# A change to a kernel

A Trainium2 kernel in raw Bass. Each change is traced through the code before it is run; then its result is given, and at the end why.

## The inputs

The reference program's inputs, by name, type and shape:

~~~text
x: float32 [4, 256, 256]
ctx_512: float32 [4, 256, 64]
L0_attn_Wq: float32 [256, 256]
L0_attn_bq: float32 [256]
L0_attn_Bq: float32 [16, 256]
L0_attn_Aq: float32 [256, 16]
L0_attn_Wk: float32 [256, 256]
L0_attn_bk: float32 [256]
L0_attn_Bk: float32 [16, 256]
L0_attn_Ak: float32 [256, 16]
L0_attn_Wv: float32 [256, 256]
L0_attn_bv: float32 [256]
L0_attn_Bv: float32 [16, 256]
L0_attn_Av: float32 [256, 16]
L0_attn_Wo: float32 [256, 256]
L0_attn_bo: float32 [256]
L0_attn_Bo: float32 [16, 256]
L0_attn_Ao: float32 [256, 16]
L0_xattn_Wq: float32 [2048, 256]
L0_xattn_w_kc_q: float32 [16, 128, 192]
L0_xattn_w_kc_kv: float32 [16, 128, 64]
L0_xattn_W_qr: float32 [16, 192, 64]
L0_xattn_W_kr: float32 [16, 64, 64]
L0_xattn_Wo: float32 [256, 2048]
L0_ffn_w_gate: float32 [1024, 256]
L0_ffn_w_up: float32 [1024, 256]
L0_ffn_w_down: float32 [256, 1024]
L0_ffn_ln_weight: float32 [1024]
L1_attn_qkv_w: float32 [768, 256]
L1_attn_qkv_b: float32 [768]
L1_attn_out_w: float32 [256, 256]
L1_attn_out_b: float32 [256]
L1_attn_alibi_slopes: float32 [16]
L1_ffn_gate_w: float32 [8, 256]
L1_ffn_w1: float32 [8, 128, 256]
L1_ffn_w2: float32 [8, 256, 128]
L1_ffn_w3: float32 [8, 128, 256]
L1_ffn_ws1: float32 [128, 256]
L1_ffn_ws2: float32 [256, 128]
L1_ffn_ws3: float32 [128, 256]
~~~

## The kernel

This version passes the check below. Parts that the changes do not touch are left out, as marked.

~~~python
from contextlib import ExitStack
import numpy as np
import concourse.bass as bass
from concourse import mybir
F32 = mybir.dt.float32
BF16 = mybir.dt.bfloat16
U32 = mybir.dt.uint32
ALU = mybir.AluOpType
ACT = mybir.ActivationFunctionType
AX = mybir.AxisListType
P = 128
BATCH, SEQ, DIM = 4, 256, 256
CTX = 64
TOK = BATCH * SEQ
TT = TOK // P
DT = DIM // P
QT = SEQ // P
BANK = 512
HALF = TOK // BANK
# ... lines 20 to 32 left out
        self.sem = sem
# ... lines 34 to 40 left out
        self.nc, self.ctx, self.io = nc, ctx, io
# ... lines 42 to 44 left out
    def counter(self, name):
        if name not in self.counters:
            self.counters[name] = Signal(self.ctx.enter_context(self.nc.semaphore(name)))
        return self.counters[name]
def load_stage(c):
    nc, io = c.nc, c.io
    c.ps = c.ctx.enter_context(nc.psum_tensor("ps", [P, 8, BANK], F32))
    c.x = c.sbuf("x", [P, TT, DIM])
    c.xnT = c.sbuf("xnT", [P, DT, TOK])
    c.ident = c.sbuf("ident", [P, P])
    c.identb = c.sbuf("identb", [P, P], BF16)
    c.qs = c.sbuf("qs", [P, ITEMS, 4, SEQ], BF16)
    c.ks = c.sbuf("ks", [P, ITEMS, 4, SEQ], BF16)
# ... lines 58 to 65 left out
            sp.dma_start(c.ident[:, :], io["ident"]).then_inc(const_in.sem, 16)
# ... lines 67 to 139 left out
    nc, io = c.nc, c.io
# ... lines 141 to 144 left out
    loaded, prod, fold = c.counter("lora_in"), c.counter("lora_prod"), c.counter("lora_fold")
# ... lines 146 to 170 left out
    for k, part in enumerate(((0, 0, 0, 1, 1, 2), (0, 1, 2, 0, 1, 0))[w]):
        sp.dma_start(dst[:, k], parts[:, part, :]).then_inc(stored.sem, 16)
def qkv_stage(c, st, name, wq, wk, wv, bias_io, scr_q, scr_k):
    nc, io = c.nc, c.io
    v = st.enter_context(nc.sbuf_tensor(f"{name}_v", [P, TT, DIM], F32))
    with ExitStack() as tmp:
# ... lines 177 to 186 left out
        with nc.Block() as block:
# ... lines 188 to 199 left out
            def _(pool):
                for g, (w, ot, half) in enumerate(groups):
                    cols = slice(half * BANK, (half + 1) * BANK)
# ... lines 203 to 258 left out
def attention_stage(c, name, hd, shared_k, scale, v, scr_q, scr_k, av_all, alibi=False):
    nc, io = c.nc, c.io
    rows = TERMS * hd
# ... lines 262 to 268 left out
    ST0, AV0, OUT0, EX0 = 2 * ITEMS, ITEMS, 1, 2
    with ExitStack() as st:
        def sb(n, shape, dt=F32):
            return st.enter_context(nc.sbuf_tensor(f"{name}_{n}", shape, dt))
        qs = c.qs
        ks = c.ks[:, :, 0:NK, :]
        vs = sb("vs", [P, ITEMS, QT, NK, SCOLS])
        pt = sb("pt", [P, 2, QT, 4 * SEQ])
        one8 = sb("one8", [P, 4 * QT])
        nm = sb("nm", [P, ITEMS, 4 * QT])
        nms = sb("nms", [P, ITEMS, 2, 4 * QT], BF16)
        mT = sb("mT", [MAXR, ITEMS, P], BF16)
# ... lines 281 to 290 left out
        m_in = [c.counter(f"at_m{i}") for i in range(ITEMS)]
        v_in = c.counter("at_v_in")
        s_done, mx_done = c.counter("at_s"), c.counter("at_mx")
# ... lines 294 to 310 left out
        with nc.Block() as block:
# ... lines 312 to 356 left out
            def _(dve):
# ... lines 358 to 378 left out
                def maximum(it, i, hh):
                    n = it * ITEMS + i
                    dve.wait_ge(s_done.sem, s_done.at(4 * n + hh + 1))
                    dve.tensor_reduce(nm[:, i, QT * hh:QT * hh + QT],
                                      c.ps[:, hh % 2, :].rearrange("p (t k) -> p t k", t=QT),
                                      AX.X, ALU.max, negate=True).then_inc(mx_done.sem, 1)
                def outputs(it, i):
                    n = it * ITEMS + i
                    dve.wait_ge(av_done.sem, av_done.at(AV0 + n + 1))
                    dve.tensor_scalar(av_all[:, i % per_seq, bass.ds(seq_of(it, i) * SEQ, SEQ)],
                                      c.ps[:, 6, 0:SEQ], 1.0, None, ALU.mult).then_inc(out_done.sem, 1)
                def body(it, last):
                    for i in range(ITEMS):
                        for hh in range(4):
                            ahead(maximum, it, i + LAG, last, hh)
                        outputs(it, i)
# ... lines 395 to 400 left out
            def _(act):
                def max_rows(it, i):
                    n = it * ITEMS + i
                    act.wait_ge(tr_done.sem, tr_done.at(n + 1))
                    act.activation(mT[:, i, :], c.ps[0:MAXR, 7, 0:P], ACT.Copy)\
                        .then_inc(mt_done.sem, 1)
                    act.wait_ge(mt_done.sem, mt_done.at(n + 1))
                    act.dma_start(qs[s_rows:P, i, :, :], mT[:, i, :]).then_inc(m_in[i].sem, 16)
                def exponentials(it, i, kt):
                    n = it * ITEMS + i
                    act.wait_ge(av_done.sem, av_done.at(AV0 + n - 1))
                    act.wait_ge(st_done.sem, st_done.at(ST0 + 2 * n + kt + 1))
                    act.activation(pt[:, i % 2, kt, :],
                                   c.ps[:, 2 + 2 * kt:4 + 2 * kt, :].rearrange("p b n -> p (b n)"),
                                   ACT.Exp, scale=scale).then_inc(exp_done.sem, 1)
                def body(it, last):
                    for i in range(ITEMS):
                        ahead(exponentials, it, i + 1, last, 0)
                        ahead(max_rows, it, i + TLAG, last)
                        ahead(exponentials, it, i + 1, last, 1)
# ... lines 421 to 426 left out
            def _(pe):
                def is_first(it, i):
                    return isinstance(it, int) and it == 0 and i == 0
                def scores(it, i, hh):
                    n = it * ITEMS + i
                    kh = 0 if shared_k else hh
                    if hh == 0:
                        pe.wait_ge(in_q[i].sem, in_q[i].at((it + 1) * 32))
                    if not is_first(it, i) or hh > 1:
                        pe.wait_ge(mx_done.sem, mx_done.at(4 * n + hh - 1))
                    if alibi:
                        pe.matmul(c.ps[:, hh % 2, :], c.identb[:, :], maskb[:, 0, :],
                                  start=True, stop=False)
                    for qt in range(QT):
                        mm = pe.matmul(c.ps[:, hh % 2, qt * SEQ:(qt + 1) * SEQ],
                                       qs[0:s_rows, i, hh, qt * P:(qt + 1) * P], ks[0:s_rows, i, kh, :],
                                       start=not alibi, stop=not alibi or qt == QT - 1)
                    mm.then_inc(s_done.sem, 1)
                def max_transpose(it, i):
                    n = it * ITEMS + i
                    if not is_first(it, i):
                        pe.wait_ge(mt_done.sem, mt_done.at(n))
                    pe.wait_ge(nl_done.sem, nl_done.at(n + 1))
                    pe.matmul(c.ps[0:MAXR, 7, 0:P], nms[:, i, :, :].rearrange("p a b -> p (a b)"),
                              c.identb[:, :], start=True, stop=True).then_inc(tr_done.sem, 1)
                def scores_t(it, i, kt):
                    n = it * ITEMS + i
                    if kt == 0:
                        pe.wait_ge(m_in[i].sem, m_in[i].at((it + 1) * 16))
                    pe.wait_ge(exp_done.sem, exp_done.at(EX0 + 2 * n - 1 + kt))
                    for hh in range(0, 4, 2):
                        bank = 2 + 2 * kt + hh // 2
                        if alibi:
                            pe.matmul(c.ps[:, bank, :], c.identb[:, :], maskb[:, 1 + kt, :],
                                      start=True, stop=False)
                        if shared_k:
                            mm = pe.matmul(c.ps[:, bank, :], ks[:, i, 0, kt * P:(kt + 1) * P],
                                           qs[:, i, hh:hh + 2, :].rearrange("p h q -> p (h q)"),
                                           start=True, stop=True)
                        else:
                            for h in range(hh, hh + 2):
                                mm = pe.matmul(c.ps[:, bank, (h % 2) * SEQ:(h % 2 + 1) * SEQ],
                                               ks[:, i, h, kt * P:(kt + 1) * P], qs[:, i, h, :],
                                               start=not alibi, stop=not alibi or h % 2 == 1)
                    mm.then_inc(st_done.sem, 1)
                def product(it, i, kt):
                    n = it * ITEMS + i
                    if kt == 0:
                        pe.wait_ge(v_in.sem, v_in.at(n + 1))
                        pe.wait_ge(out_done.sem, out_done.at(OUT0 + n))
                    pe.wait_ge(exp_done.sem, exp_done.at(EX0 + 2 * n + kt + 1))
                    for hh in range(4):
                        mm = pe.matmul(c.ps[SCOLS * hh:SCOLS * (hh + 1), 6, 0:SEQ],
                                       vs[:, i, kt, 0 if shared_k else hh, :],
                                       pt[:, i % 2, kt, hh * SEQ:(hh + 1) * SEQ],
                                       start=(kt == 0), stop=(kt == QT - 1))
                    if kt == QT - 1:
                        mm.then_inc(av_done.sem, 1)
# ... lines 485 to 494 left out
                def body(it, last):
                    for i in range(ITEMS):
                        ahead(scores, it, i + LAG, last, 0)
                        ahead(scores_t, it, i + 1, last, 0)
                        ahead(scores, it, i + LAG, last, 1)
                        product(it, i, 0)
                        ahead(max_transpose, it, i + TLAG, last)
                        ahead(scores, it, i + LAG, last, 2)
                        product(it, i, 1)
                        ahead(scores, it, i + LAG, last, 3)
                        ahead(scores_t, it, i + 1, last, 1)
# ... lines 506 to 524 left out
def normalise_stage(c, st, name, groups, hd, av_all, wo, bias_io):
    nc, io = c.nc, c.io
    heads = 4 * groups
    nb = groups * P // BANK
    with ExitStack() as tmp:
        def sb(n, shape, dt=F32):
            return tmp.enter_context(nc.sbuf_tensor(f"{name}_{n}", shape, dt))
        rec = sb("rec", [P, TT, heads])
        on = sb("on", [P, TT, heads, hd])
# ... lines 534 to 543 left out
        with nc.Block() as block:
# ... lines 545 to 576 left out
            def _(dve):
# ... lines 578 to 583 left out
                for t in range(TT):
                    dve.wait_ge(tr_done.sem, tr_done.at(t + 1))
                    dve.reciprocal(rec[:, t, :], out_view(t)[:, :, hd:hd + 1].squeeze(2)).then_inc(rec_done.sem, 1)
# ... lines 587 to 599 left out
            if wo is not None:
                @block.sync
                def _(sp):
                    sp.dma_start(bo[:, :], io[bias_io][3:4, :].broadcast_to([P, DIM])).then_inc(bias_in.sem, 16)
                @block.gpsimd
                def _(pool):
                    pool.wait_ge(bias_in.sem, bias_in.at(16))
                    pool.tensor_tensor(c.x[:, :, :], c.x[:, :, :],
                                       bo[:, :].unsqueeze(1).broadcast_to([P, TT, DIM]), ALU.add)\
                        .then_inc(xb_done.sem, 1)
                @block.scalar
                def _(act):
                    for t in range(TT):
                        act.wait_ge(t2_done.sem, t2_done.at(t + 1))
                        act.activation(onT[:, :, t * P:(t + 1) * P],
                                       c.ps[:, 4 + t % 2, 0:DIM].rearrange("p (t n) -> p t n", t=DT),
                                       ACT.Copy).then_inc(onT_done.sem, 1)
        for s in (tr_done, rec_done, on_done, x_done):
            s.done(TT)
        if wo is not None:
# ... lines 620 to 623 left out
PAIRS = 8
HK, DCQ, R = 128, 192, 64
def context_stage(c, st):
    nc, io = c.nc, c.io
    kvr = st.enter_context(nc.sbuf_tensor("m_kvr", [P, TT, CTX], F32))
    kvT = st.enter_context(nc.sbuf_tensor("m_kvT", [P, TOK], F32))
    with ExitStack() as tmp:
        def sb(n, shape, dt=F32):
            return tmp.enter_context(nc.sbuf_tensor(f"mc_{n}", shape, dt))
        raw = sb("raw", [P, TT, CTX])
        rot = sb("rot", [P, TT, CTX])
        tab = sb("tab", [P, 2, QT, CTX])
        t1 = sb("t1", [P, TT, CTX])
        loaded, step, tr = c.counter("mc_in"), c.counter("mc_step"), c.counter("mc_tr")
        half = CTX // 2
        with nc.Block() as block:
            @block.sync
            def _(sp):
# ... lines 642 to 645 left out
                sp.dma_start(tab[:, :, :, :], io["rope_k"]).then_inc(loaded.sem, 16)
            @block.vector
            def _(dve):
                def by_seq(a):
                    return a.rearrange("p (b t) d -> p b (t d)", t=QT)
                def table(k):
                    return tab[:, k, :, :].rearrange("p t d -> p (t d)").unsqueeze(1)\
                        .broadcast_to([P, BATCH, QT * CTX])
                dve.memset(kvT[:, :], 0.0).then_inc(step.sem, 1)
                dve.wait_ge(loaded.sem, 64)
                dve.tensor_tensor(by_seq(t1[:, :, :]), by_seq(raw[:, :, :]), table(0), ALU.mult)\
                    .then_inc(step.sem, 1)
                dve.tensor_tensor(by_seq(rot[:, :, :]), by_seq(rot[:, :, :]), table(1), ALU.mult)\
                    .then_inc(step.sem, 1)
                dve.wait_ge(step.sem, 3)
                dve.tensor_tensor(kvr[:, :, :], t1[:, :, :], rot[:, :, :], ALU.add).then_inc(step.sem, 1)
                dve.wait_ge(tr.sem, 1)
                dve.tensor_copy(kvT[0:CTX, :], c.ps[0:CTX, 0:2, :].rearrange("p b n -> p (b n)"))\
# ... lines 664 to 666 left out
            def _(pe):
                pe.wait_ge(step.sem, 4)
                for t in range(TT):
                    mm = pe.transpose(c.ps[0:CTX, t // 4, (t % 4) * P:(t % 4 + 1) * P], kvr[:, t, :],
                                      c.ident[:, :])
                mm.then_inc(tr.sem, 1)
    return kvr, kvT
def mla_stages(c):
    nc, io = c.nc, c.io
    layer_norm(c, "ln2")
    with ExitStack() as st:
        kvr, kvT = context_stage(c, st)
        def sb(n, shape, dt=F32):
            return st.enter_context(nc.sbuf_tensor(f"m_{n}", shape, dt))
        ctxn = sb("ctxn", [P, PAIRS, TOK])
        nw = sb("nw", [P, PAIRS, DIM])
        with ExitStack() as tmp:
            mla_pairs(c, tmp, kvr, kvT, ctxn, nw)
        y_done, x_done = c.counter("mo_y"), c.counter("mo_x")
        with nc.Block() as block:
            @block.tensor
            def _(pe):
                for t in range(TT):
                    for p in range(PAIRS):
                        mm = pe.matmul(c.ps[:, t, 0:DIM], ctxn[:, p, t * P:(t + 1) * P], nw[:, p, :],
                                       start=(p == 0), stop=(p == PAIRS - 1))
                    mm.then_inc(y_done.sem, 1)
            @block.vector
            def _(dve):
                for t in range(TT):
                    dve.wait_ge(y_done.sem, t + 1)
                    dve.tensor_tensor(c.x[:, t, :], c.ps[:, t, 0:DIM], c.x[:, t, :], ALU.add)\
                        .then_inc(x_done.sem, 1)
                dve.wait_ge(x_done.sem, TT)
def mla_pairs(c, st, kvr, kvT, ctxn, nw):
    nc, io = c.nc, c.io
    def sb(n, shape, dt=F32):
        return st.enter_context(nc.sbuf_tensor(f"mp_{n}", shape, dt))
    wq2, wkq = sb("wq2", [P, 2, DIM]), sb("wkq", [P, 2, DCQ])
    wr = sb("wr", [P, 2, 3, 2 * R])
    wkr = sb("wkr", [P, 2 * R])
    wkv, wo = sb("wkv", [P, 2, CTX]), sb("wo", [P, 2, DIM])
    tab = sb("tab", [P, 2, 3, SEQ])
    mp = sb("mp", [P, DT, 2 * DCQ])
    qcs = sb("qcs", [P, HALF, 3, 2, BANK])
# ... lines 712 to 749 stand in the diff
                sp.dma_start(wq2[:, :, :], io["m_wq"][p]).then_inc(w_a.sem, 16)
                sp.dma_start(wkq[:, :, :], io["m_wkq"][p]).then_inc(w_a.sem, 16)
            def load_r(p):
                sp.dma_start(wr[:, :, :, :], io["m_wr"][p]).then_inc(w_r.sem, 16)
            def load_n(p):
                sp.dma_start(wkv[:, :, :], io["m_wkv"][p]).then_inc(w_n.sem, 16)
# ... lines 756 to 767 stand in the diff
                sp.wait_ge(n_done.sem, it * 1)
                load_n(bass.ds(it, 1))
                sp.wait_ge(stt.sem, it * 4)
                for h in range(2):
# ... lines 772 to 778 stand in the diff
                pool.memset(ks[m_row(h), h, :], 1.0).then_inc(prep.sem, 1)
# ... lines 780 to 953 stand in the diff
    wb = st.enter_context(nc.sbuf_tensor("f_wb", [P, 3, DT * FFN], BF16))
    mean = st.enter_context(nc.sbuf_tensor("f_mean", [P, 3], F32))
    with ExitStack() as tmp:
        def sb(n, shape, dt=F32):
            return tmp.enter_context(nc.sbuf_tensor(f"fw_{n}", shape, dt))
        w = sb("w", [P, 3, DT * FFN])
        junk = sb("junk", [P, DT * FFN])
        asum, inv, ones = sb("asum", [P, 3]), sb("inv", [P, 3]), sb("ones", [P, P])
        w_in = [c.counter(f"fw_in{k}") for k in range(3)]
        summed, total, step, q = c.counter("fw_sum"), c.counter("fw_total"), c.counter("fw_step"), c.counter("fw_q")
        with nc.Block() as block:
            @block.sync
            def _(sp):
                for k in range(3):
                    sp.dma_start(w[:, k, :], io["f_w"][k]).then_inc(w_in[k].sem, 16)
            @block.scalar
            def _(act):
                for k in range(3):
                    act.wait_ge(w_in[k].sem, 16)
                    if k:
                        act.wait_ge(summed.sem, k)
                    act.activation(junk[:, :], w[:, k, :], ACT.Abs, accum_out=asum[:, k:k + 1])\
                        .then_inc(summed.sem, 1)
            @block.tensor
            def _(pe):
                pe.wait_ge(step.sem, 1)
                pe.wait_ge(summed.sem, 3)
                pe.matmul(c.ps[:, 0, 0:3], ones[:, :], asum[:, :], start=True, stop=True)\
                    .then_inc(total.sem, 1)
            @block.vector
            def _(dve):
                dve.memset(ones[:, :], 1.0).then_inc(step.sem, 1)
                dve.wait_ge(total.sem, 1)
                dve.tensor_scalar(mean[:, :], c.ps[:, 0, 0:3], 1.0 / (FFN * DIM), QUANT_EPS, ALU.mult, ALU.max)\
                    .then_inc(step.sem, 1)
                dve.wait_ge(step.sem, 2)
                dve.reciprocal(inv[:, :], mean[:, :]).then_inc(step.sem, 1)
                dve.wait_ge(step.sem, 3)
                for k in range(3):
                    dve.tensor_scalar(w[:, k, :], w[:, k, :], inv[:, k:k + 1], ROUND, ALU.mult, ALU.add)\
# ... lines 994 to 1003 left out
def quantise(dve, tile, scale, out, sig, first, n):
    dve.tensor_scalar(tile, tile, scale, INT8_MAX, ALU.mult, ALU.min).then_inc(sig.sem, 1)
# ... lines 1006 to 1009 left out
def ffn_stages(c):
    nc, io = c.nc, c.io
    with ExitStack() as st:
        wb, mean = ternary_weights(c, st)
        layer_norm(c, "ln3", want_t=False)
        def sb(n, shape, dt=F32):
            return st.enter_context(nc.sbuf_tensor(f"f_{n}", shape, dt))
# ... lines 1017 to 1019 left out
        xqT = sb("xqT", [P, DT, TOK], BF16)
        h = sb("h", [P, TT, FFN])
        sg = sb("sg", [P, 2, FFN])
        a_s, q_s, tr, ev = c.counter("f_a"), c.counter("f_q"), c.counter("f_tr"), c.counter("f_ev")
# ... lines 1024 to 1028 left out
        with nc.Block() as block:
            @block.vector
            def _(dve):
                dve.tensor_reduce(amax[:, :], c.xn[:, :, :], AX.X, ALU.max, apply_absolute_value=True)\
# ... lines 1033 to 1036 left out
                dve.reciprocal(qsc[:, :], amax[:, :]).then_inc(a_s.sem, 1)
                dve.wait_ge(a_s.sem, 3)
                dve.tensor_scalar(qsc[:, :], qsc[:, :], INT8_MAX, None, ALU.mult).then_inc(a_s.sem, 1)
                for k in range(2):
                    dve.tensor_scalar(deq[:, k, :], amax[:, :], mean[:, k:k + 1], 1.0 / INT8_MAX,
                                      ALU.mult, ALU.mult).then_inc(a_s.sem, 1)
# ... lines 1043 to 1045 left out
                for t in range(TT):
                    dve.wait_ge(silu.sem, t + 1)
                    b = 4 * (t % 2) + 2
                    dve.scalar_tensor_tensor(h[:, t, :], c.ps[:, b:b + 2, :].rearrange("p b n -> p (b n)"),
                                             deq[:, 1, t:t + 1], sg[:, t % 2, :], ALU.mult, ALU.mult)\
                        .then_inc(hd.sem, 1)
            @block.tensor
            def _(pe):
# ... lines 1054 to 1058 left out
                mm.then_inc(tr.sem, 1)
# ... lines 1060 to 1071 left out
            def _(act):
                act.wait_ge(tr.sem, 1)
                for dt in range(DT):
                    act.activation(xqT[:, dt, :], bank16(dt), ACT.Copy).then_inc(ev.sem, 1)
                for t in range(TT):
# ... lines 1077 to 1080 left out
                    act.activation(sg[:, t % 2, :], c.ps[:, b:b + 2, :].rearrange("p b n -> p (b n)"),
                                   ACT.Silu, scale=deq[:, 0, t:t + 1]).then_inc(silu.sem, 1)
        with ExitStack() as tmp:
            def sb2(n, shape, dt=F32):
                return tmp.enter_context(nc.sbuf_tensor(f"f2_{n}", shape, dt))
# ... lines 1086 to 1096 left out
            with nc.Block() as block:
                @block.sync
                def _(sp):
                    sp.dma_start(lnw[:, :], io["f_ln"].broadcast_to([P, FFN])).then_inc(lnw_in.sem, 16)
# ... lines 1101 to 1116 left out
                def _(dve):
# ... lines 1118 to 1121 left out
                    dve.reciprocal(rstd[:, :], rstd[:, :]).then_inc(r_s.sem, 1)
# ... lines 1123 to 1172 left out
def layer1_attentions(c, stages):
    nc, io = c.nc, c.io
    with ExitStack() as st:
        with ExitStack() as own:
# ... lines 1177 to 1187 left out
            av = own.enter_context(nc.sbuf_tensor("a1_av", [P, 4, TOK], F32))
# ... lines 1189 to 1193 left out
        with ExitStack() as own:
            v = own.enter_context(nc.sbuf_tensor("x1_v", [P, TT, CTX], F32))
            split_context(c, v)
            av = own.enter_context(nc.sbuf_tensor("x1_av", [P, 8, TOK], F32))
            attention_stage(c, "x1", 8, True, 8.0 ** -0.5, v, c.scr_xq, c.scr_xk, av)
            normalise_stage(c, own, "x1n", 8, 8, av, None, None)
def split_context(c, v):
    nc, io = c.nc, c.io
    with ExitStack() as tmp:
        def sb(n, shape, dt=F32):
            return tmp.enter_context(nc.sbuf_tensor(f"xs_{n}", shape, dt))
# ... lines 1205 to 1207 left out
        v_in, tr, k_s, qh, q_r, q_m, ql, stored, cleared = (
# ... lines 1209 to 1211 left out
        with nc.Block() as block:
# ... lines 1213 to 1222 left out
            def _(pool):
                for k, (tile, first) in enumerate(((c.qs[:, :, :, :], 0), (c.ks[:, :, 0:1, :], 0),
                                                   (c.qs[:, :, :, :], 96), (c.ks[:, :, 0:1, :], 96))):
                    rows = slice(0, 96) if first == 0 else slice(96, P - 2)
# ... lines 1227 to 1260 left out
def moe_stages(c):
    nc, io = c.nc, c.io
    layer_norm(c, "ln6")
    NX = EXPERTS + 1
    with ExitStack() as st:
        def sb(n, shape, dt=F32):
            return st.enter_context(nc.sbuf_tensor(f"x_{n}", shape, dt))
# ... lines 1268 to 1344 left out
        with nc.Block() as block:
# ... lines 1346 to 1356 left out
            def _(dve):
                dve.sem_inc(down.sem, D0)
                with dve.Fori(0, NX // BUF) as it:
                    for k in range(2 * BUF):
                        b, half = k // 2, k % 2
                        n = it * (2 * BUF) + k
                        cols = slice(half * BANK, (half + 1) * BANK)
# ... lines 1364 to 1385 left out
            def _(pool):
                with pool.Fori(0, NX // BUF) as it:
                    for k in range(2 * BUF):
                        b, half = k // 2, k % 2
                        n = it * (2 * BUF) + k
                        cols = slice(half * BANK, (half + 1) * BANK)
# ... lines 1392 to 1438 left out
def build_program(nc, io, out):
    with ExitStack() as ctx:
# ... lines 1441 to 1450 left out
        with ExitStack() as st:
            wT = lora_fold(c, st, None)
            v = qkv_stage(c, st, "a0", wT[:, 0], wT[:, 1], wT[:, 2], "L0_bias", c.scr_q, c.scr_k)
            av = st.enter_context(nc.sbuf_tensor("a0_av", [P, 4, TOK], F32))
# ... lines 1455 to 1465 left out
def _constants():
# ... lines 1467 to 1474 left out
    def rope(length, dim):
        inv = (np.float32(1.0) / np.float32(10000.0) ** (np.arange(0, dim, 2, dtype=np.float32) / np.float32(dim)))
# ... lines 1477 to 1481 left out
    rope_q = np.stack([np.concatenate([t.T, t.T]).reshape(3, P, SEQ) for t in (cos_q, sin_moved)])
# ... lines 1483 to 1486 left out
    return dict(ident=np.eye(P, dtype=np.float32), masks=masks, pos=pos,
                rope_q=rope_q.transpose(2, 0, 1, 3), rope_k=rope_k.transpose(2, 0, 1, 3))
def _columns(rows):
    return rows.reshape(len(rows), DT, P).transpose(2, 0, 1)
def _layout(inputs):
# ... lines 1492 to 1494 left out
    io = {
        "x": c(a["x"].reshape(TOK, DIM)),
        "ident": k["ident"], "masks": c(k["masks"]), "pos": c(k["pos"]),
        "L0_WT": np.stack([a[f"L0_attn_W{n}"].T for n in "qkvo"]),
        "L0_B": np.stack([a[f"L0_attn_B{n}"] for n in "qkvo"]),
        "L0_AT": np.stack([a[f"L0_attn_A{n}"].T for n in "qkvo"]),
# ... lines 1501 to 1505 left out
    wr = np.zeros((PAIRS, 2, 2 * DCQ, 2, R), np.float32)
    for h in range(2):
        for cs, moved in enumerate((wqr, np.roll(wqr, -(DCQ // 2), 1))):
            wr[:, cs, h * DCQ:(h + 1) * DCQ, h] = moved[h::2]
    wkr = np.zeros((PAIRS, P, 2, R), np.float32)
    for h in range(2):
        wkr[:, 0:CTX, h] = a["L0_xattn_W_kr"][h::2]
    pairs = lambda w, r: w.reshape(PAIRS, 2, P, r).transpose(0, 2, 1, 3)
# ... lines 1514 to 1542 left out
    io = {n: nc.dram_tensor(f"in_{n}", v.shape, mybir.dt.from_np(v.dtype), kind="ExternalInput").ap()
          for n, v in arrays.items()}
# ... lines 1545 to 1548 left out
~~~

## The check

Each version is built for the chip and then run in the instruction-level simulator with its race detector on. The run must end, and the outputs must be finite and agree with the reference within bounds. A version can fail by a data race, a semaphore race, a deadlock, NaN or inf, wrong values, a read of memory that it has not written, or a refusal by the build. The simulator fills memory that was never written with NaN and refuses most reads of bytes that still belong to an earlier tile.

## Change 1, to the kernel above

~~~diff
--- before.py
+++ after.py
@@ -712,38 +712,41 @@
     qa = sb("qa", [P, 2, TOK])
     ks = sb("ks", [P, 2, TOK])
     zero = sb("zero", [1, TOK])
-    nm = sb("nm", [P, 2, BATCH, QT])
-    MR = 2 * BATCH * QT
-    mT = sb("mT", [MR, P])
+    nm = sb("nm", [P, HALF, 2, BATCH // HALF, QT])
+    MR = 2 * BATCH // HALF * QT
+    mT = sb("mT", [MR, HALF, P])
     pt = sb("pt", [P, 2, 2, QT, SEQ])
     ones = sb("ones", [P, R])
-    cr, sm = sb("cr", [P, TOK]), sb("sm", [P, TOK])
-    lns = sb("lns", [P, TOK])
+    inv = sb("inv", [P, 2, SEQ])
     tab_in, prep = c.counter("mp_tab"), c.counter("mp_prep")
     w_a, w_k, w_r, w_n = (c.counter("mp_wa"), c.counter("mp_wk"), c.counter("mp_wr"), c.counter("mp_wn"))
     kr, k_ev = c.counter("mp_kr"), c.counter("mp_k_ev")
     a_done, mp_done = c.counter("mp_a"), c.counter("mp_mp")
     qb, rope, qr = c.counter("mp_qb"), c.counter("mp_rope"), c.counter("mp_qr")
-    q_ev, q_ev2, z_in, m_in = (c.counter("mp_q_ev"), c.counter("mp_q_ev2"), c.counter("mp_z_in"),
-                               c.counter("mp_m_in"))
+    q_ev, q_ev2, z_in = c.counter("mp_q_ev"), c.counter("mp_q_ev2"), c.counter("mp_z_in")
+    m_in = [c.counter(f"mp_m_in{half}") for half in range(HALF)]
     s_done, mx = c.counter("mp_s"), c.counter("mp_mx")
     tr, mt = c.counter("mp_tr"), c.counter("mp_mt")
     n_done, nw_done = c.counter("mp_n"), c.counter("mp_nw")
-    stt, ex, av, out = c.counter("mp_st"), c.counter("mp_ex"), c.counter("mp_av"), c.counter("mp_out")
-    ln_done, inv_done, cn = c.counter("mp_ln"), c.counter("mp_inv"), c.counter("mp_cn")
-    OUT0, CN0, Z0 = 1, 1, 1
+    stt, ex, av = c.counter("mp_st"), c.counter("mp_ex"), c.counter("mp_av")
+    inv_done, out = c.counter("mp_inv"), c.counter("mp_out")
+    OUT0, Z0 = 2, 1
     TILE_ORDER = (1, 0, 2)
     QB_BANKS = (2, 3, 0, 1)
+    S_BANKS = (0, 1, 0, 1, 2, 3, 0, 1)
     def rows(h):
         return slice(R * h, R * h + R)
     def m_row(h):
         return slice(R * (1 - h), R * (1 - h) + 1)
     def half_cols(half):
         return slice(half * BANK, (half + 1) * BANK)
+    def pairs(engine, body):
+        with engine.Fori(0, PAIRS - 1) as it:
+            body(it, False)
+        body(PAIRS - 1, True)
     with nc.Block() as block:
         @block.sync
         def _(sp):
-            sp.dma_start(tab[:, :, :, :], io["rope_q"]).then_inc(tab_in.sem, 16)
             def load_k(p):
                 sp.dma_start(wkr[:, :], io["m_wkr"][p]).then_inc(w_k.sem, 16)
             def load_a(p):
@@ -756,12 +759,13 @@
                 sp.dma_start(wo[:, :, :], io["m_wo"][p]).then_inc(w_n.sem, 16)
             load_k(0)
             load_a(0)
+            sp.dma_start(tab[:, :, :, :], io["rope_q"]).then_inc(tab_in.sem, 16)
             load_r(0)
             load_n(0)
             with sp.Fori(1, PAIRS) as it:
                 sp.wait_ge(kr.sem, it * 2)
                 load_k(bass.ds(it, 1))
-                sp.wait_ge(a_done.sem, it * 2)
+                sp.wait_ge(a_done.sem, it * 1)
                 load_a(bass.ds(it, 1))
                 sp.wait_ge(qr.sem, it * 2)
                 load_r(bass.ds(it, 1))
@@ -772,7 +776,7 @@
                     sp.dma_start(qa[m_row(h), h, :], zero[:, :]).then_inc(z_in.sem, 16)
         @block.gpsimd
         def _(pool):
-            for tile, value in ((qa[:, :, :], 0.0), (ks[:, :, :], 0.0), (ones[:, :], 1.0), (zero[:, :], 0.0)):
+            for tile, value in ((ks[:, :, :], 0.0), (qa[:, :, :], 0.0), (ones[:, :], 1.0), (zero[:, :], 0.0)):
                 pool.memset(tile, value).then_inc(prep.sem, 1)
             pool.wait_ge(prep.sem, 4)
             for h in range(2):
@@ -780,174 +784,229 @@
             pool.wait_ge(prep.sem, 6)
         @block.vector
         def _(dve):
+            def rotate(it, k):
+                half, tile = k // 3, TILE_ORDER[k % 3]
+                dve.wait_ge(qb.sem, it * 6 + (k + 1))
+                for cs in range(2):
+                    dve.tensor_tensor(
+                        qcs[:, half, tile, cs, :].rearrange("p (b q) -> p b q", q=SEQ),
+                        c.ps[:, QB_BANKS[k % 4], :].rearrange("p (b q) -> p b q", q=SEQ),
+                        tab[:, cs, tile, :].unsqueeze(1).broadcast_to([P, 2, SEQ]), ALU.mult)\
+                        .then_inc(rope.sem, 1)
+            def queries(it, half):
+                dve.wait_ge(qr.sem, it * 2 + (half + 1))
+                dve.tensor_copy(qa[rows(1), 1, half_cols(half)], c.ps[rows(1), 4 + half, :])\
+                    .then_inc(q_ev2.sem, 1)
+            def maximum(it, k):
+                b, h = k // 2, k % 2
+                dve.wait_ge(s_done.sem, it * 8 + (k + 1))
+                dve.tensor_reduce(nm[:, b // 2, h, b % 2, :],
+                                  c.ps[:, S_BANKS[k], :].rearrange("p (t k) -> p t k", t=QT),
+                                  AX.X, ALU.max, negate=True).then_inc(mx.sem, 1)
+            def outputs(it, b):
+                dve.wait_ge(av.sem, it * 4 + (b + 1))
+                cols = slice(b * SEQ, (b + 1) * SEQ)
+                dve.reciprocal(inv[:, b % 2, :], c.ps[:, 6 + b % 2, SEQ:2 * SEQ]).then_inc(inv_done.sem, 1)
+                dve.wait_ge(inv_done.sem, it * 4 + (b + 1))
+                dve.tensor_tensor(ctxn[:, bass.ds(it, 1), cols].squeeze(1), c.ps[:, 6 + b % 2, 0:SEQ],
+                                  inv[:, b % 2, :], ALU.mult).then_inc(out.sem, 1)
+            def body(it, last):
+                for k in range(5):
+                    rotate(it, k)
+                queries(it, 0)
+                rotate(it, 5)
+                for k in range(4):
+                    maximum(it, k)
+                queries(it, 1)
+                for k in range(4, 8):
+                    maximum(it, k)
+                dve.wait_ge(n_done.sem, it + 1)
+                dve.tensor_scalar(nw[:, bass.ds(it, 1), :].squeeze(1), c.ps[:, 5, 0:DIM], 1.0, None, ALU.mult)\
+                    .then_inc(nw_done.sem, 1)
+                for b in range(BATCH):
+                    outputs(it, b)
             dve.sem_inc(out.sem, OUT0)
-            dve.sem_inc(cn.sem, CN0)
             dve.sem_inc(z_in.sem, Z0)
             dve.wait_ge(tab_in.sem, 16)
             dve.wait_ge(prep.sem, 6)
-            with dve.Fori(0, PAIRS) as it:
-                dve.wait_ge(a_done.sem, it * 2 + 2)
-                dve.tensor_copy(mp[:, 1, :], c.ps[:, 1, 0:2 * DCQ]).then_inc(mp_done.sem, 1)
-                for k in range(6):
-                    half, tile = k // 3, TILE_ORDER[k % 3]
-                    dve.wait_ge(qb.sem, it * 6 + (k + 1))
-                    for cs in range(2):
-                        dve.tensor_tensor(
-                            qcs[:, half, tile, cs, :].rearrange("p (b q) -> p b q", q=SEQ),
-                            c.ps[:, QB_BANKS[k % 4], :].rearrange("p (b q) -> p b q", q=SEQ),
-                            tab[:, cs, tile, :].unsqueeze(1).broadcast_to([P, 2, SEQ]), ALU.mult)\
-                            .then_inc(rope.sem, 1)
-                for half in range(HALF):
-                    dve.wait_ge(qr.sem, it * 2 + (half + 1))
-                    dve.tensor_copy(qa[rows(1), 1, half_cols(half)], c.ps[rows(1), 4 + half, :])\
-                        .then_inc(q_ev2.sem, 1)
-                for k in range(8):
-                    dve.wait_ge(s_done.sem, it * 8 + (k + 1))
-                    dve.tensor_reduce(nm[:, k % 2, k // 2, :],
-                                      c.ps[:, k % 2, :].rearrange("p (t k) -> p t k", t=QT),
-                                      AX.X, ALU.max, negate=True).then_inc(mx.sem, 1)
-                dve.wait_ge(n_done.sem, it + 1)
-                dve.tensor_scalar(nw[:, bass.ds(it, 1), :].squeeze(1), c.ps[:, 5, 0:DIM], 1.0, None, ALU.mult)\
-                    .then_inc(nw_done.sem, 1)
-                dve.wait_ge(cn.sem, it + CN0)
-                for b in range(BATCH):
-                    dve.wait_ge(av.sem, it * 4 + (b + 1))
-                    dve.tensor_copy(cr[:, b * SEQ:(b + 1) * SEQ], c.ps[:, 6, 0:SEQ]).then_inc(out.sem, 1)
-                    dve.tensor_copy(sm[:, b * SEQ:(b + 1) * SEQ], c.ps[:, 6, SEQ:2 * SEQ]).then_inc(out.sem, 1)
-                dve.wait_ge(out.sem, it * 8 + (OUT0 + 8))
-                dve.wait_ge(inv_done.sem, it + 1)
-                dve.tensor_tensor(ctxn[:, bass.ds(it, 1), :].squeeze(1), cr[:, :], sm[:, :], ALU.mult)\
-                    .then_inc(cn.sem, 1)
+            pairs(dve, body)
         @block.scalar
         def _(act):
+            def keys(p):
+                for half in range(HALF):
+                    act.wait_ge(kr.sem, p * 2 + (half + 1))
+                    for h in range(2):
+                        act.activation(ks[rows(h), h, half_cols(half)], c.ps[rows(h), half, :], ACT.Copy)\
+                            .then_inc(k_ev.sem, 1)
+            def folded(p):
+                act.wait_ge(a_done.sem, p + 1)
+                act.activation(mp[:, :, :], c.ps[:, 0:2, 0:2 * DCQ], ACT.Copy).then_inc(mp_done.sem, 1)
+            def queries(it, half):
+                act.wait_ge(qr.sem, it * 2 + (half + 1))
+                act.activation(qa[rows(0), 0, half_cols(half)], c.ps[rows(0), 4 + half, :], ACT.Copy)\
+                    .then_inc(q_ev.sem, 1)
+            def max_rows(it, half):
+                act.wait_ge(tr.sem, it * 2 + (half + 1))
+                act.activation(mT[:, half, :], c.ps[0:MR, 7, 0:P], ACT.Copy).then_inc(mt.sem, 1)
+                act.wait_ge(mt.sem, it * 2 + (half + 1))
+                for h in range(2):
+                    act.dma_start(qa[m_row(h), h, half_cols(half)], mT[h * MR // 2:(h + 1) * MR // 2, half, :])\
+                        .then_inc(m_in[half].sem, 16)
+            def exponentials(it, b):
+                act.wait_ge(stt.sem, it * 4 + (b + 1))
+                if b >= 2:
+                    act.wait_ge(av.sem, it * 4 + (b - 1))
+                act.activation(pt[:, b % 2, :, :, :].rearrange("p h t q -> p (h t q)"),
+                               c.ps[:, 2 + 2 * (b % 2):4 + 2 * (b % 2), :].rearrange("p b n -> p (b n)"),
+                               ACT.Exp).then_inc(ex.sem, 1)
+            def body(it, last):
+                queries(it, 0)
+                queries(it, 1)
+                max_rows(it, 0)
+                exponentials(it, 0)
+                max_rows(it, 1)
+                exponentials(it, 1)
+                if not last:
+                    folded(it + 1)
+                exponentials(it, 2)
+                exponentials(it, 3)
+                if not last:
+                    keys(it + 1)
+            folded(0)
             act.wait_ge(prep.sem, 6)
-            with act.Fori(0, PAIRS) as it:
-                for half in range(HALF):
-                    act.wait_ge(kr.sem, it * 2 + (half + 1))
-                    for h in range(2):
-                        act.activation(ks[rows(h), h, half_cols(half)], c.ps[rows(h), 6 + half, :], ACT.Copy)\
-                            .then_inc(k_ev.sem, 1)
-                act.wait_ge(a_done.sem, it * 2 + 1)
-                act.activation(mp[:, 0, :], c.ps[:, 0, 0:2 * DCQ], ACT.Copy).then_inc(mp_done.sem, 1)
-                for half in range(HALF):
-                    act.wait_ge(qr.sem, it * 2 + (half + 1))
-                    act.activation(qa[rows(0), 0, half_cols(half)], c.ps[rows(0), 4 + half, :], ACT.Copy)\
-                        .then_inc(q_ev.sem, 1)
-                act.wait_ge(tr.sem, it + 1)
-                act.activation(mT[:, :], c.ps[0:MR, 7, 0:P], ACT.Copy).then_inc(mt.sem, 1)
-                act.wait_ge(mt.sem, it + 1)
-                for h in range(2):
-                    act.dma_start(qa[m_row(h), h, :], mT[h * MR // 2:(h + 1) * MR // 2, :]).then_inc(m_in.sem, 16)
-                for b in range(BATCH):
-                    act.wait_ge(stt.sem, it * 4 + (b + 1))
-                    if b >= 2:
-                        act.wait_ge(av.sem, it * 4 + (b - 1))
-                    act.activation(pt[:, b % 2, :, :, :].rearrange("p h t q -> p (h t q)"),
-                                   c.ps[:, 2 + 2 * (b % 2):4 + 2 * (b % 2), :].rearrange("p b n -> p (b n)"),
-                                   ACT.Exp).then_inc(ex.sem, 1)
-                act.wait_ge(out.sem, it * 8 + (OUT0 + 8))
-                act.activation(lns[:, :], sm[:, :], ACT.Ln).then_inc(ln_done.sem, 1)
-                act.wait_ge(ln_done.sem, it + 1)
-                act.activation(sm[:, :], lns[:, :], ACT.Exp, scale=-1.0).then_inc(inv_done.sem, 1)
+            keys(0)
+            pairs(act, body)
         @block.tensor
         def _(pe):
-            pe.wait_ge(prep.sem, 6)
-            with pe.Fori(0, PAIRS) as it:
-                pe.wait_ge(w_k.sem, it * 16 + 16)
-                pe.wait_ge(out.sem, it * 8 + OUT0)
+            def keys(p):
+                pe.wait_ge(w_k.sem, p * 16 + 16)
+                pe.wait_ge(mp_done.sem, p + 1)
                 for half in range(HALF):
-                    pe.matmul(c.ps[:, 6 + half, :], wkr[:, :], kvT[:, half_cols(half)],
+                    pe.matmul(c.ps[:, half, :], wkr[:, :], kvT[:, half_cols(half)],
                               start=True, stop=True).then_inc(kr.sem, 1)
-                pe.wait_ge(w_a.sem, it * 32 + 32)
+            def fold(p):
+                pe.wait_ge(w_a.sem, p * 32 + 32)
                 for dt in range(DT):
                     for h in range(2):
                         mm = pe.matmul(c.ps[:, dt, h * DCQ:(h + 1) * DCQ], wq2[:, h, dt * P:(dt + 1) * P],
                                        wkq[:, h, :], start=True, stop=True)
-                    mm.then_inc(a_done.sem, 1)
-                def packed(k):
-                    half, tile = k // 3, TILE_ORDER[k % 3]
-                    if k == 0:
-                        pe.wait_ge(mp_done.sem, it * 2 + 2)
-                    if k >= 4:
-                        pe.wait_ge(rope.sem, it * 12 + 2 * (k - 3))
-                    for dt in range(DT):
-                        mm = pe.matmul(c.ps[:, QB_BANKS[k % 4], :], mp[:, dt, tile * P:(tile + 1) * P],
-                                       c.xnT[:, dt, half_cols(half)], start=(dt == 0), stop=(dt == DT - 1))
-                    mm.then_inc(qb.sem, 1)
-                def scored_both(half):
-                    pe.wait_ge(rope.sem, it * 12 + (6 * half + 2))
-                    for cs in range(2):
-                        pe.matmul(c.ps[:, 4 + half, :], wr[:, cs, 1, :], qcs[:, half, 1, cs, :],
-                                  start=(cs == 0), stop=False, skip_group_check=True)
-                def scored_own(half):
-                    pe.wait_ge(rope.sem, it * 12 + (6 * half + 6))
-                    for cs in range(2):
-                        for h, tile in ((0, 0), (1, 2)):
-                            mm = pe.matmul(c.ps[rows(h), 4 + half, :], wr[:, cs, tile, rows(h)],
-                                           qcs[:, half, tile, cs, :], start=False, stop=(cs == 1),
-                                           skip_group_check=True)
-                    mm.then_inc(qr.sem, 1)
-                pe.wait_ge(w_r.sem, it * 16 + 16)
-                for k in range(4):
-                    packed(k)
-                scored_both(0)
-                packed(4)
-                scored_own(0)
-                packed(5)
-                scored_both(1)
-                scored_own(1)
-                pe.wait_ge(k_ev.sem, it * 4 + 4)
-                pe.wait_ge(q_ev.sem, it * 2 + 2)
-                pe.wait_ge(q_ev2.sem, it * 2 + 2)
-                pe.wait_ge(z_in.sem, it * 32 + Z0)
-                for k in range(8):
-                    b, h = k // 2, k % 2
-                    if k >= 2:
-                        pe.wait_ge(mx.sem, it * 8 + (k - 1))
-                    else:
-                        pe.wait_ge(rope.sem, it * 12 + 12)
-                    keys = ks[:, h, b * SEQ:(b + 1) * SEQ]
-                    for qt in range(QT):
-                        q0 = b * SEQ + qt * P
-                        mm = pe.matmul(c.ps[:, k % 2, qt * SEQ:(qt + 1) * SEQ], qa[:, h, q0:q0 + P], keys,
-                                       start=True, stop=True)
-                    mm.then_inc(s_done.sem, 1)
+                mm.then_inc(a_done.sem, 1)
+            def packed(it, k):
+                half, tile = k // 3, TILE_ORDER[k % 3]
+                if k == 0:
+                    pe.wait_ge(mp_done.sem, it + 1)
+                if k == 2:
+                    pe.wait_ge(k_ev.sem, it * 4 + 4)
+                if k >= 4:
+                    pe.wait_ge(rope.sem, it * 12 + 2 * (k - 3))
+                for dt in range(DT):
+                    mm = pe.matmul(c.ps[:, QB_BANKS[k % 4], :], mp[:, dt, tile * P:(tile + 1) * P],
+                                   c.xnT[:, dt, half_cols(half)], start=(dt == 0), stop=(dt == DT - 1))
+                mm.then_inc(qb.sem, 1)
+            def scored_both(it, half):
+                if half == 0:
+                    pe.wait_ge(w_r.sem, it * 16 + 16)
+                pe.wait_ge(rope.sem, it * 12 + (6 * half + 2))
+                for cs in range(2):
+                    pe.matmul(c.ps[:, 4 + half, :], wr[:, cs, 1, :], qcs[:, half, 1, cs, :],
+                              start=(cs == 0), stop=False, skip_group_check=True)
+            def scored_own(it, half):
+                pe.wait_ge(rope.sem, it * 12 + (6 * half + 6))
+                for cs in range(2):
+                    for h, tile in ((0, 0), (1, 2)):
+                        mm = pe.matmul(c.ps[rows(h), 4 + half, :], wr[:, cs, tile, rows(h)],
+                                       qcs[:, half, tile, cs, :], start=False, stop=(cs == 1),
+                                       skip_group_check=True)
+                mm.then_inc(qr.sem, 1)
+            def scores(it, k):
+                b, h = k // 2, k % 2
+                if k == 0:
+                    pe.wait_ge(rope.sem, it * 12 + 8)
+                    pe.wait_ge(z_in.sem, it * 32 + Z0)
+                if k % 4 == 0:
+                    pe.wait_ge(q_ev.sem, it * 2 + (k // 4 + 1))
+                    pe.wait_ge(q_ev2.sem, it * 2 + (k // 4 + 1))
+                if k in (2, 3):
+                    pe.wait_ge(mx.sem, it * 8 + (k - 1))
+                if k in (6, 7):
+                    pe.wait_ge(mx.sem, it * 8 + (k - 3))
+                for qt in range(QT):
+                    q0 = b * SEQ + qt * P
+                    mm = pe.matmul(c.ps[:, S_BANKS[k], qt * SEQ:(qt + 1) * SEQ], qa[:, h, q0:q0 + P],
+                                   ks[:, h, b * SEQ:(b + 1) * SEQ], start=True, stop=True)
+                mm.then_inc(s_done.sem, 1)
+            def max_transpose(it, half):
+                pe.wait_ge(mx.sem, it * 8 + 4 * (half + 1))
+                if half == 0:
+                    pe.wait_ge(out.sem, it * 4 + OUT0)
+                else:
+                    pe.wait_ge(mt.sem, it * 2 + 1)
+                pe.transpose(c.ps[0:MR, 7, 0:P], nm[:, half, :, :, :].rearrange("p h b t -> p (h b t)"),
+                             c.ident[:, :]).then_inc(tr.sem, 1)
+            def output_weight(it):
                 pe.wait_ge(w_n.sem, it * 32 + 32)
                 for h in range(2):
                     mm = pe.matmul(c.ps[rows(h), 5, 0:DIM], wkv[:, h, :], wo[:, h, :], start=True, stop=True)
                 mm.then_inc(n_done.sem, 1)
-                pe.wait_ge(mx.sem, it * 8 + 8)
-                pe.transpose(c.ps[0:MR, 7, 0:P], nm[:, :, :, :].rearrange("p h b t -> p (h b t)"),
-                             c.ident[:, :]).then_inc(tr.sem, 1)
-                pe.wait_ge(m_in.sem, it * 32 + 32)
-                def scores_t(b):
-                    if b == 1:
-                        pe.wait_ge(nw_done.sem, it + 1)
-                    if b >= 2:
-                        pe.wait_ge(ex.sem, it * 4 + (b - 1))
-                    for h in range(2):
-                        bank = 2 + 2 * (b % 2) + h
-                        queries = slice(b * SEQ, (b + 1) * SEQ)
-                        for kt in range(QT):
-                            keys = ks[:, h, b * SEQ + kt * P:b * SEQ + (kt + 1) * P]
-                            dst = c.ps[:, bank, kt * SEQ:(kt + 1) * SEQ]
-                            mm = pe.matmul(dst, keys, qa[:, h, queries], start=True, stop=True)
-                    mm.then_inc(stt.sem, 1)
-                def product(b):
-                    pe.wait_ge(ex.sem, it * 4 + (b + 1))
-                    pe.wait_ge(out.sem, it * 8 + (OUT0 + 2 * b))
-                    for cols, lhs in ((slice(0, SEQ), None), (slice(SEQ, 2 * SEQ), ones)):
-                        for kt in range(QT):
-                            for h in range(2):
-                                w = kvr[:, b * QT + kt, :] if lhs is None else ones[:, :]
-                                mm = pe.matmul(c.ps[rows(h), 6, cols], w, pt[:, b % 2, h, kt, :],
-                                               start=(kt == 0), stop=(kt == QT - 1))
-                    mm.then_inc(av.sem, 1)
-                scores_t(0)
-                for b in range(1, BATCH):
-                    scores_t(b)
-                    product(b - 1)
-                product(BATCH - 1)
+            def scores_t(it, b):
+                if b % 2 == 0:
+                    pe.wait_ge(m_in[b // 2].sem, it * 32 + 32)
+                if b == 0:
+                    pe.wait_ge(mx.sem, it * 8 + 6)
+                if b == 1:
+                    pe.wait_ge(nw_done.sem, it + 1)
+                if b >= 2:
+                    pe.wait_ge(ex.sem, it * 4 + (b - 1))
+                for h in range(2):
+                    for kt in range(QT):
+                        mm = pe.matmul(c.ps[:, 2 + 2 * (b % 2) + h, kt * SEQ:(kt + 1) * SEQ],
+                                       ks[:, h, b * SEQ + kt * P:b * SEQ + (kt + 1) * P],
+                                       qa[:, h, b * SEQ:(b + 1) * SEQ], start=True, stop=True)
+                mm.then_inc(stt.sem, 1)
+            def product(it, b):
+                pe.wait_ge(ex.sem, it * 4 + (b + 1))
+                pe.wait_ge(out.sem, it * 4 + (OUT0 - 1 + b))
+                if b == 1:
+                    pe.wait_ge(mt.sem, it * 2 + 2)
+                for part in range(2):
+                    for kt in range(QT):
+                        for h in range(2):
+                            mm = pe.matmul(c.ps[rows(h), 6 + b % 2, part * SEQ:(part + 1) * SEQ],
+                                           (kvr[:, b * QT + kt, :], ones[:, :])[part], pt[:, b % 2, h, kt, :],
+                                           start=(kt == 0), stop=(kt == QT - 1))
+                mm.then_inc(av.sem, 1)
+            def body(it, last):
+                for k in range(4):
+                    packed(it, k)
+                scored_both(it, 0)
+                packed(it, 4)
+                scored_own(it, 0)
+                packed(it, 5)
+                for k in range(4):
+                    scores(it, k)
+                scored_both(it, 1)
+                scored_own(it, 1)
+                max_transpose(it, 0)
+                for k in range(4, 8):
+                    scores(it, k)
+                output_weight(it)
+                scores_t(it, 0)
+                max_transpose(it, 1)
+                scores_t(it, 1)
+                product(it, 0)
+                if not last:
+                    fold(it + 1)
+                scores_t(it, 2)
+                product(it, 1)
+                scores_t(it, 3)
+                if not last:
+                    keys(it + 1)
+                product(it, 2)
+                product(it, 3)
+            pe.wait_ge(prep.sem, 6)
+            fold(0)
+            keys(0)
+            pairs(pe, body)
 FT = FFN // P
 def ternary_weights(c, st):
     nc, io = c.nc, c.io
~~~

### Trace

1. Diff, in order.
 - Buffers: `nm` becomes [P, HALF, 2, 2, QT]; MR goes 16 to 8; `mT` becomes [8, HALF, P]; `cr`, `sm`, `lns` (12 KiB per partition) go and `inv` [P,2,SEQ] (2 KiB) comes.
 - Semaphores: `m_in` becomes two; `ln_done`, `cn` go; OUT0=2; `S_BANKS` and `pairs` are new.
 - sync: `tab` load moves; `a_done` wait becomes it*1.
 - gpsimd: memset order of `ks` and `qa` swaps.
 - vector: bodies split; outputs use reciprocal and multiply from banks 6 and 7.
 - scalar: `keys` (banks 0,1), `folded` (banks 0,1), per-half `max_rows`, exponentials; pair it+1 is prefetched.
 - tensor: fold and keys of it+1 are issued inside body it; the scores spread over banks 0-3.

2. Start-up. PE: `fold(0)` writes banks 0,1 and gives a_done=1. ACT `folded(0)` waits a_done 1, reads `c.ps[:, 0:2, 0:2 * DCQ]` (2x384) into `mp` [P,2,384], giving mp_done=1. PE `keys(0)` waits mp_done 1, writes banks 0,1, kr=2. ACT `keys(0)` waits kr 1, 2 and evacuates: k_ev=4. Bank 0 is read while PE writes bank 1: different banks. `keys(0)` writes `ks` after `prep` 6, so after the memsets and the ones rows. Rows(h) of ks[h] do not contain m_row(h). `packed(0)` and `packed(1)` write banks 2,3; k==2 waits k_ev 4 before bank 0. This closes.

3. Prior occupants of banks 2,3 for `packed` at it=1: body 0's exponentials of b=2 (banks 2,3) and b=3 (banks 4,5). PE `product(0,2)` waits ex 3, product(0,3) ex 4. So banks 2-5 are free before body 1. Closed.

4. `packed(4)` writes bank 2 after rope it*12+2: the rotate of k=0 emits two increments, in order on DVE. `packed(5)` writes bank 3 after rope 4. `scored_both(0)` needs rope 2 (tile 1, k=0): right. `scored_own(0)` needs rope 6 (k=0..2). Bank 4 is free.
 DVE order: rotate 0..4, queries(0), rotate(5). queries(0) needs qr 1, from scored_own(0), issued after packed(4), before packed(5). No cycle.

5. Scores. k=0 waits rope it*12+8: rotates 0..3 done, so QB banks 2,3,0,1 of the first round are read. Scores 0,1 use banks 0,1. Scores 2,3 use banks 0,1 with mx 1, 2. The first half's queries wait q_ev, q_ev2 at 1. Rotate(4), rotate(5) sit in banks 2,3, untouched so far. DVE does rotate(5) before the maxima; packed(5) precedes scores on PE. scored_both(1) waits rope 6*1+2=8; scored_own(1) rope 12. Good.
 scores 4,5 use banks 2,3: scored_own(1) waited for rope 12 earlier on PE, closing rotates 4,5. Scores 6,7 use banks 0,1, waiting mx 3 and 4, the readers of scores 2,3. DVE: maxima 0-3, queries(1), maxima 4-7. queries(1) waits qr 2; scored_own(1) follows scores 3, which needs mx 2. No cycle. S_BANKS[k] agrees on both sides.

6. Is `k_ev` at it*4+4 covering all keys? Yes, at packed(2), before scores.

7. Max transpose half 0: waits mx it*8+4, out it*4+OUT0. At it=0: out 2 (primed). At it=1: out 6 = 2+4, all outputs of pair 0 done, so bank 7's output(3) is read. nm[:, 0] indices: b//2=0 for k 0-3; [h, b%2, t]. MR = 2*4//2*2 = 8. The flattened transpose output is [8,128] into bank 7, fp32 in and fp32 out. Its rows order is h,b,t: mT[h*4:(h+1)*4, half,:] gives four rows of 128 = 512 columns of qa[m_row(h), h, half_cols]: (b,t,p) = b*256+t*128+p. Correct. Source 4x128, destination 1x512: the same reshaping form as before, with smaller counts.
 Half 1: waits mt it*2+1, so bank 7 was read by max_rows(0). mx 8. Good.
 nm reuse: maximum(it+1, 0) overwrites nm[:,0] after the transposes; s_done of it+1 comes from PE after transposes in program order, and MATMULs complete in order. The Trainium skill's TensorE page states that matmuls start and complete in program order.

8. Is the `mT` DMA's source overwritten in the next pair? mT[:, half] at it+1 is written after tr(it+1), which PE issues after scores_t waited m_in[half] full at (it+1)*32. Both halves are waited: b=0 for half 0, b=2 for half 1. ordered through PE. Each m_in gets two DMAs of 16 per pair, waited at it*32+32: full total, no partial wait; the next pair's DMAs come after this wait via PE then tr. No semaphore mix.

9. Does the m row of qa conflict with scores? Scores for half 0 must read qa with m_row zero: rows R*(1-h). max_rows(0) DMA writes qa[m_row(h), h, columns 0:512], while scores 4-7 read columns 512-1023. The transpose half 0 is issued after scores 0-3, which mx 4 proves complete. Good. Half 1 after mx 8. The zero reload by sync: waits stt it*4 then writes qa m_row whole, z_in. stt 4 of pair it-1 means all scores_t done, reading qa. PE waits z_in it*32+1: priming Z0=1 with 32 more per pair; both DMAs needed. At it=0 it waits 1, Z0 inc; dve's priming is a separate increment. At it=1, 33 is the sum of all. Pair 1's zero DMAs land before scores; m-row DMA comes after. The loop's next zero DMA at it=2 waits stt 8, after PE waited z_in 33. Closed.
 queries writes at it+1 to qa rows(h): qr of it+1 on PE after all scores_t(it). At it=0, the memset of qa precedes through prep 6: ACT and DVE both wait. PE waits prep 6 too.

10. scores_t. b=0 uses banks 2,3: previous contents are scores 4,5, read by maxima 4,5: `mx 6` wait. m_in[0] 32. b=1 uses banks 4,5: bank 4 read by ACT queries(0) and DVE queries(0): q_ev 1; PE waited both at scores 0 and 4. Bank 5 holds qr half 1, then output_weight writes 5 after scores 4's q_ev 2, q_ev2 2 waits. nw_done then guards scores_t(1). Matches.
 b=2 waits ex it*4+1, m_in[1]; b=3 ex it*4+2.
 DVE nw copy waits n_done after maximum 7; PE issues output_weight after scores 7 without further mx. No cycle.

11. product. b=0 in bank 6, out it*4+1: at it=1 that is 5, meaning outputs 0..2 of pair 0 done; bank 6's last user is output(2), fine. Already implied by max_transpose at 6. b=1 in bank 7: out it*4+2; mt it*2+2 so max_rows(1) has read bank 7. b=2 in bank 6: out it*4+3 = 2+1, output 0 done. b=3: out 4+.. = output 1 done. Good.
 Does product(0) in bank 6 race anything? max_transpose is in bank 7 only. keys moved off banks 6,7. Good.
 pt[:, b%2]: exp b>=2 waits av it*4+b-1, product b-2 done. exp 0 at it+1: is product(2), product(3) of it done? stt of it+1 is later on PE, completed in order. Closed.

12. `fold(it+1)` writes banks 0,1 within body it, after product(0). Prior readers: maxima 6,7 in banks 0,1. Does PE wait mx 8? max_transpose(1) waits mx it*8+8. Yes. mp overwritten by folded(it+1): readers packed(it) precede a_done on PE. wq2/wkq reload waits a_done it*1, matching one increment per fold; the a_done wait in sync at it=1 is 1.
 ACT order: exponentials 1, folded(it+1), exponentials 2. folded needs a_done, PE after product(0), which needs ex 1. OK. scores_t(2) needs ex 1. `keys(it+1)` on PE waits mp_done it+2 before banks 0,1: `p + 1` with p=it+1. ACT folded precedes exp 2; no cycle with product(2). ACT keys(it+1) writes ks after exponentials 3: exp 3 waits stt 4, so scores_t(3), ks's last reader, is done. Good.
 packed(it+1, 2) overwrites bank 0 after k_ev (it+1)*4+4.
 w_k reload waits kr it*2; w_r waits qr it*2; w_n n_done. w_k wait is p*16+16. The sync loop order is load_k, load_a, load_r, load_n, zeros at index it. load_k(1) waits kr 2 (early). load_a(1) waits a_done 1, needed by fold(1) in body 0: good. load_k(2) comes after zeros for pair 1, which wait stt 4, scores_t(0,3); keys(1) is after that and uses w_k 32, already loaded. fold(2) in body 1 needs load_a(2): kr 4 from keys(1) in body 0, a_done 2: met. No deadlock.
 w_a counter 2 DMAs: 32 per load, next load gated by a_done. w_k next likewise.

13. Outputs on DVE: `reciprocal` reads PSUM once; the multiply takes one PSUM input and SBUF `inv`, legal. wait inv_done it*4+b+1 closes the read after write. inv[:, b%2] reuse: reciprocal b=2 overwrites the slot read by multiply b=0, same engine, with no wait on `out` of b=0. Is that ordered? av it*4+3 comes from product(2), which waited out it*4+3 = multiply 0's increment. At it+1, b=0: PE waited out all. Closed. `ctxn` write uses bass.ds(it,1), and with last, bass.ds(7,1). `outputs` at body end; block end: is `ctxn`'s last `out` awaited? The next Block's PE reads ctxn; earlier x_done and cn had no final wait either in the old form, so the Block boundary's own synchronisation carries it, as in `context_stage`, whose final copy is followed only by unseen lines.

14. qcs reuse: rotate at it+1 k=0 overwrites qcs[half 0, tile 1] read by scored_both(it), before qb(it+1) on PE. Closed. In-order matmul accumulation: scored_both(0) start clears bank 4 both column groups (128 outputs), then scored_own adds start=False: unchanged pattern; between them packed(4) is another bank.

15. PSUM collisions: scores_t(1) in bank 4/5, ACT exp 0 in 2,3; DVE nw read of 5 waited. output 0 reads bank 6 while PE product(1) writes 7 and fold 0,1. queries(0): ACT rows 0-63, DVE rows 64-127, bank 4: different quadrants. DVE reciprocal and the multiply are same engine. ACT folded reads 0:2 while PE scores_t(2) writes 2,3. None found.

16. Numerics: reciprocal replaces Exp(-Ln); sums include the max term near 1, so no zero or inf. Order of z_in semaphore priming: `dve.sem_inc(z_in)` and DMA increments to z_in of pair 1 need stt, after PE's wait at it=0. `out` priming: increments 2 precede the loop on DVE. `pairs` with it = PAIRS-1 int and `bass.ds(7,1)`: `it * 32` fine; `it + 1` passed to `folded` is a register expression, as `it + 1` in old waits.

17. Forecast. No wait was found missing. The riskiest new access is `fold(it + 1)` into banks 0,1 while maxima 6,7 may read them; `pe.wait_ge(mx.sem, it * 8 + 4 * (half + 1))` in `max_transpose(it, 1)` closes it. Remaining risk lies in the builder's treatment of the mixed loop and peeled body and in transitive semaphore proofs. A pass is expected.

Verdict before the run: it passes the check (chance of passing: 79 in 100).

### Result

The version passed the check.

## Why change 1 passed

A near version failed with a data race:

~~~text
RaceCondition: Single-core race (core 0)
READ(mp_wr) without proper synchronization with prior op WRITE(mp_wr) that updates mp_wr to 16, but this READ only waited on mp_wr >= 0. The prior op is SDMA packets on HWDGE queue of SP (qSPDynamicHW) engines 0,1,2,3,4,5,6,7,8,9,10,11,12,13,14,15 (#75 on engine 0).
Prior Instruction I-2013 :  SP DMACopy out=[dt.float32@mp_wr_set:[[768, 128], [1, 768]]] in=[dt.float32@in_m_wr_set:[[768, 128], [1, 768]]] queue=qSPDynamicHW mode=Copy oob_is_err=True cce_op=AluOpType.bypass single_packet=False ant_dge_precooked=True  update:S[mp_wr]+=16
[cut]
~~~

From that version to this one:

~~~diff
--- before.py
+++ after.py
@@ -905,4 +905,6 @@
                 mm.then_inc(qb.sem, 1)
             def scored_both(it, half):
+                if half == 0:
+                    pe.wait_ge(w_r.sem, it * 16 + 16)
                 pe.wait_ge(rope.sem, it * 12 + (6 * half + 2))
                 for cs in range(2):
~~~

One wait that the split could lose, and that the near version lacks, is the one for the `wr` weights. The old loop waited on `w_r` once, before its first `packed`. The change splits that body into functions, and the wait now stands only in `scored_both`, under `if half == 0:`, as `pe.wait_ge(w_r.sem, it * 16 + 16)`.

`load_r` adds 16 per pair, so pair 0 waits for 16, pair 1 for 32 and pair 7 for 128. `scored_both(it, 0)` holds the pair's first read of `wr`. `scored_own(it, 0)` and both half-1 calls follow on the same PE stream, so one wait covers them. In the other direction SP reloads only after `sp.wait_ge(qr.sem, it * 2)`, once both `scored_own` calls of the previous pair are done.

The near version lacks exactly these two lines. Its message names the SP DMACopy into `mp_wr`, which updates the semaphore to 16, and a READ that "only waited on mp_wr >= 0". The reader is likely the first `wr` matmul in `scored_both`; the message cut does not print it. The message states the rule for the simulator. The Trainium skill's DMA page agrees: only the full increment means that the data has landed. The simulator pass settles nothing about the chip.

The trace in hindsight. The bank, `out` and `mx` counts of steps 2 to 12 carry the forecast. Step 12 gives the reload side, "w_r waits qr it*2", but no step checks PE's `w_r` wait before reading `wr`, the one whose absence fails; step 17's "No wait was found missing" thus skipped it.

Step 13 is false in "earlier x_done and cn had no final wait either": `dve.wait_ge(x_done.sem, TT)` is printed in `mla_stages`, in the next Block. Its closing of the last `ctxn` write rests on a guess about the Block boundary and on left-out lines. The pass settles that doubt, and step 17's about the mixed loop and peeled body, for the simulator only.

To carry over. When a loop body is split into per-step functions, list each DMA-loaded operand and find its first reader in the new issue order, then check that this reader stands behind a wait for the full count of its load, in its own function or earlier.
